# A change to a kernel

A Trainium2 kernel in Tile for eight cores. Each change is traced through the code before it is run; then its result is given, and at the end why.

## The inputs

From the reference program:

~~~python
kernel_name = 'mk_flamingo_gated_d1_seqx_r8_808dc8'
~~~

The reference program's inputs, by name, type and shape, before any split over the cores:

~~~text
x: bfloat16 [2, 512, 128]
ctx_1024: bfloat16 [2, 32, 128]
g_xattn: bfloat16 [1]
g_ffn: bfloat16 [1]
L0_xattn_Wq: bfloat16 [128, 128]
L0_xattn_bq: bfloat16 [128]
L0_xattn_Wk: bfloat16 [128, 128]
L0_xattn_bk: bfloat16 [128]
L0_xattn_Wv: bfloat16 [128, 128]
L0_xattn_bv: bfloat16 [128]
L0_xattn_Wo: bfloat16 [128, 128]
L0_ffn_Wg: bfloat16 [8, 128]
L0_ffn_W1: bfloat16 [8, 128, 512]
L0_ffn_b1: bfloat16 [8, 512]
L0_ffn_W2: bfloat16 [8, 512, 128]
L0_ffn_b2: bfloat16 [8, 128]
~~~

## The kernel

This version passes the check below.

~~~python
import numpy as np
import ml_dtypes
from concourse import mybir
import concourse.bass as bass
BF = mybir.dt.bfloat16
F32 = mybir.dt.float32
U32 = mybir.dt.uint32
ACT = mybir.ActivationFunctionType
ALU = mybir.AluOpType
AX = mybir.AxisListType
ENG = mybir.EngineType
def input_shard_spec():
    return {
        "x": (("core_a",), ("core_b", "hbm"), None),
        "ctx_1024": (("core_a",), None, None),
    }
def kernel(tc, ins, outs):
    with tc.sbuf_pool(name="sb", bufs=1) as sb, tc.psum_pool(name="ps", bufs=1) as ps:
        body(tc, ins, outs, sb, ps)
def body(tc, ins, outs, sb, ps):
    nc = tc.nc
    out = outs[0]
    x, ctx = ins["x"], ins["ctx_1024"]
    Wq, Wk, Wv, Wo = (ins["L0_xattn_" + n] for n in ("Wq", "Wk", "Wv", "Wo"))
    bq, bk, bv = (ins["L0_xattn_" + n] for n in ("bq", "bk", "bv"))
    Wg, W1, b1, W2, b2 = (ins["L0_ffn_" + n] for n in ("Wg", "W1", "b1", "W2", "b2"))
    V, A, P, T, SY = nc.vector, nc.scalar, nc.gpsimd, nc.tensor, nc.sync
    every = [sb.tile([128, 512], BF, name="every%d" % h) for h in range(2)]
    with tc.manual_schedule(engines={ENG.PE, ENG.Activation, ENG.DVE, ENG.Pool, ENG.SP}):
        def S(shape, dt, name):
            return sb.tile(shape, dt, name=name)
        allb = ps.tile([128, 8, 512], F32, name="allb")
        def bank(n, dt, name):
            return allb[:, n] if dt == F32 else allb[:, n].bitcast(dt)
        def mm(o, l, r, start, stop):
            return T.matmul(o, l, r, start=start, stop=stop, skip_group_check=True)
        x_sb = S([128, 128], BF, "x_sb")
        ctx_sb = S([128, 128], BF, "ctx_sb")
        wk_sb, wq_sb, wv_sb, wo_sb = (S([128, 128], BF, n) for n in ("wk_sb", "wq_sb", "wv_sb", "wo_sb"))
        bkc, bqc, bvc = (S([128, 1], BF, n) for n in ("bkc", "bqc", "bvc"))
        gc = S([128, 2], BF, "gc")
        BR = S([128, 512], BF, "BR")
        wg_sb = S([128, 128], BF, "wg_sb")
        b2s = S([128, 128], BF, "b2s")
        w1_sb = S([128, 8, 512], BF, "w1_sb")
        w2_sb = S([128, 8, 4, 128], BF, "w2_sb")
        dummy = S([128, 512], BF, "dummy")
        ident = S([128, 128], BF, "ident")
        perm = S([128, 2, 16, 4], BF, "perm")
        mask16 = S([128, 16], BF, "mask16")
        em = S([128, 4, 16], BF, "em")
        Gx = S([128, 128], BF, "Gx")
        eps, one = S([128, 1], F32, "eps"), S([128, 1], F32, "one")
        A.preload_act_table_set("natural_log_exp_and_others")
        V.memset(dummy[:], 0.0)
        V.memset(ident[:], 0.0)
        V.memset(perm[:], 0.0)
        V.memset(mask16[:], 1.0)
        V.memset(em[:], 1.0)
        V.memset(eps[:], 1e-5)
        V.memset(one[:], 1.0)
        V.memset(ctx_sb[32:64, :], 0.0)
        V.memset(ctx_sb[64:128, :], 0.0)
        V.memset(BR[:], 0.0)
        V.memset(wg_sb[:], 0.0)
        V.memset(b2s[:], 0.0)
        V.memset(Gx[:], 0.0)
        SY.dma_start(out=x_sb[:], in_=x[0])
        SY.dma_start(out=wk_sb[:], in_=Wk[:, :])
        SY.dma_start(out=ctx_sb[0:32, :], in_=ctx[0])
        SY.dma_start(out=wq_sb[:], in_=Wq[:, :])
        SY.dma_start(out=bkc[:], in_=bk[:].unsqueeze(1))
        SY.dma_start(out=bqc[:], in_=bq[:].unsqueeze(1))
        SY.dma_start(out=wv_sb[:], in_=Wv[:, :])
        SY.dma_start(out=gc[:, 0:1], in_=ins["g_xattn"][:].unsqueeze(0).to_broadcast([128, 1]))
        SY.dma_start(out=gc[:, 1:2], in_=ins["g_ffn"][:].unsqueeze(0).to_broadcast([128, 1]))
        SY.dma_start(out=wo_sb[:], in_=Wo[:, :])
        SY.dma_start(out=wg_sb[0:8, :], in_=Wg[:, :])
        SY.dma_start(out=BR[0:8, :], in_=b1[:, :])
        SY.dma_start(out=bvc[:], in_=bv[:].unsqueeze(1))
        for e in range(0, 8, 2):
            SY.dma_start(out=w1_sb[:, e:e + 2, :], in_=W1[e:e + 2].rearrange("e h i -> h e i"))
        SY.dma_start(out=b2s[0:8, :], in_=b2[:, :])
        for e in range(0, 8, 2):
            SY.dma_start(out=w2_sb[:, e:e + 2], in_=W2[e:e + 2].rearrange("e (p c) h -> p e c h", c=4))
        P.affine_select(out=ident[:], in_=ident[:], compare_op=ALU.not_equal, fill=1.0, base=0,
                        pattern=[[-1, 128]], channel_multiplier=1)
        P.affine_select(out=perm[:], in_=perm[:], compare_op=ALU.not_equal, fill=1.0, base=0,
                        pattern=[[-4, 2], [-8, 16], [-1, 4]], channel_multiplier=1)
        permf = perm[:].rearrange("p h a b -> p (h a b)")
        P.affine_select(out=mask16[:], in_=mask16[:], compare_op=ALU.is_ge, fill=0.0, base=0,
                        pattern=[[-8, 16]], channel_multiplier=1)
        P.affine_select(out=mask16[:], in_=mask16[:], compare_op=ALU.is_ge, fill=0.0, base=7,
                        pattern=[[8, 16]], channel_multiplier=-1)
        kmask = S([128, 16, 32], BF, "kmask")
        P.tensor_copy(kmask[:], mask16[:].unsqueeze(2).to_broadcast([128, 16, 32]))
        P.affine_select(out=em[:], in_=em[:], compare_op=ALU.is_ge, fill=0.0, base=0,
                        pattern=[[128, 4], [-32, 16]], channel_multiplier=1)
        P.affine_select(out=em[:], in_=em[:], compare_op=ALU.is_ge, fill=0.0, base=31,
                        pattern=[[-128, 4], [32, 16]], channel_multiplier=-1)
        ef = S([128, 4, 16, 8], BF, "ef")
        for j in range(4):
            P.tensor_copy(ef[:, j], em[:, j].unsqueeze(2).to_broadcast([128, 16, 8]))
        tgx, tgf = S([128, 1], F32, "tgx"), S([128, 1], F32, "tgf")
        P.tensor_scalar(tgx[:], gc[:, 0:1], 30.0, None, op0=ALU.min)
        P.tensor_scalar(tgf[:], gc[:, 1:2], 30.0, None, op0=ALU.min)
        cent = S([128, 128], BF, "cent")
        V.tensor_scalar(cent[:], ident[:], -1.0 / 128, None, op0=ALU.add)
        iota = S([128, 8], F32, "iota")
        P.iota(iota[:], pattern=[[1, 8]], base=0, channel_multiplier=0, allow_small_or_imprecise_dtypes=True)
        wb = bank(7, F32, "wb")
        def warm(k, n=512):
            for _ in range(k):
                mm(wb[:, 0:n], dummy[:, 0:128], dummy[:, 0:n], True, True)
        def sel(r, n):
            return ident[:, r:r + 1].to_broadcast([128, n])
        b1v = BR[:].rearrange("e (p c) -> e p c", c=4)
        hbank = (6, 7, 2, 3, 4, 0, 1, 5)
        groups = ((0, 1), (2, 3, 4), (5, 6), (7,))
        hp = {e: allb[:, b] for e, b in enumerate(hbank)}
        started = set()
        def prefill(e, cs=(0, 1, 2, 3)):
            for c in cs:
                mm(hp[e][:, 128 * c:128 * c + 128], b1v[:, :, c], sel(e, 128), e not in started, False)
                started.add(e)
        warm(4)
        warm(2, 128)
        st1 = S([128, 6], F32, "st1")
        V.bn_stats(st1[:], x_sb[:])
        mv1 = S([128, 2], F32, "mv1")
        V.bn_aggr(mv1[:], st1[:])
        ln1 = S([128, 1], F32, "ln1")
        r1 = S([128, 1], BF, "r1")
        xc = S([128, 128], BF, "xc")
        V.tensor_scalar(xc[:], x_sb[:], mv1[:, 0:1], None, op0=ALU.subtract)
        t0 = bank(0, BF, "t0")
        T.transpose(t0[:, 0:128], wk_sb[:], ident[:])
        warm(1, 128)
        t1 = bank(3, BF, "t1")
        T.transpose(t1[:, 0:128], ctx_sb[:], ident[:])
        wkT = S([128, 128], BF, "wkT")
        A.activation(ln1[:], mv1[:, 1:2], ACT.Ln, bias=eps[:])
        A.copy(wkT[:], t0[:, 0:128])
        A.activation(r1[:], ln1[:], ACT.Exp, scale=-0.5)
        t3 = bank(1, F32, "t3")
        mm(t3[:, 0:128], xc[:], permf, True, True)
        warm(2, 128)
        t2 = bank(2, BF, "t2")
        T.transpose(t2[:, 0:128], wq_sb[:], ident[:])
        ctxT = S([128, 4, 32], BF, "ctxT")
        V.tensor_copy(ctxT[:], t1[:, 0:32].unsqueeze(1).to_broadcast([128, 4, 32]))
        wqT = S([128, 128], BF, "wqT")
        V.tensor_copy(wqT[:], t2[:, 0:128])
        xcT = S([128, 128], BF, "xcT")
        A.copy(xcT[:], t3[:, 0:128])
        kt = bank(0, F32, "kt")
        mm(kt[:, 0:32], wkT[:], ctxT[:, 0], True, True)
        rb = bank(4, F32, "rb")
        mm(rb[:, 0:128], r1[:].to_broadcast([128, 128]), permf, True, True)
        warm(3, 128)
        ktb = S([128, 32], BF, "ktb")
        A.activation(ktb[:], kt[:, 0:32], ACT.Identity, bias=bkc[:])
        rbs = S([128, 128], F32, "rbs")
        A.copy(rbs[:], rb[:, 0:128])
        q0 = bank(1, F32, "q0")
        mm(q0[:, 0:128], wqT[:], xcT[:], True, True)
        warm(3, 128)
        KB = S([128, 16, 32], BF, "KB")
        KBf = KB[:].rearrange("p h m -> p (h m)")
        def mask_k(i):
            V.tensor_tensor(KB[:, 8 * i:8 * i + 8], ktb[:].unsqueeze(1).to_broadcast([128, 8, 32]),
                            kmask[:, 8 * i:8 * i + 8], op=ALU.mult)
        mask_k(0)
        qT = S([128, 128], BF, "qT")
        V.tensor_tensor(qT[:], q0[:, 0:128], rbs[:], op=ALU.mult)
        mask_k(1)
        sA, sB = bank(2, F32, "sA"), bank(3, F32, "sB")
        sTA, sTB = bank(0, F32, "sTA"), bank(4, F32, "sTB")
        bqb = bqc[:].to_broadcast([128, 128])
        nm = S([128, 16], BF, "nm")
        pT = S([128, 512], BF, "pT")
        v4 = bank(6, F32, "v4")
        v4b = S([128, 128], BF, "v4b")
        A.activation(tgx[:], tgx[:], ACT.Exp, scale=2.0)
        for i, s in enumerate((sA, sB)):
            mm(s[:, 0:256], bqb, KBf[:, 256 * i:256 * i + 256], True, False)
            mm(s[:, 0:256], qT[:], KBf[:, 256 * i:256 * i + 256], False, True)
            if i == 0:
                t5 = bank(5, BF, "t5")
                T.transpose(t5[:, 0:128], wv_sb[:], ident[:])
                wvT = S([128, 128], BF, "wvT")
                A.copy(wvT[:], t5[:, 0:128])
            V.tensor_reduce(nm[:, 8 * i:8 * i + 8], s[:, 0:256].rearrange("p (h m) -> p h m", h=8), AX.X, ALU.max,
                            negate=True)
        for i, s in enumerate((sTA, sTB)):
            for j in range(2):
                k = 256 * i + 128 * j
                mm(s[:, 128 * j:128 * j + 128], KBf[:, k:k + 128], bqb, j == 0, False)
                mm(s[:, 128 * j:128 * j + 128], KBf[:, k:k + 128], qT[:], False, False)
                if i == 1 and j == 0:
                    mm(v4[:, 0:128], ctxT[:].rearrange("p j m -> p (j m)"), wvT[:], True, True)
        A.activation(tgx[:], tgx[:], ACT.Ln, bias=one[:])
        A.activation(tgx[:], tgx[:], ACT.Exp, scale=-1.0)
        A.copy(v4b[:], v4[:, 0:128])
        VB = S([128, 4, 128], BF, "VB")
        V.tensor_tensor(VB[:], v4b[:].unsqueeze(1).to_broadcast([128, 4, 128]),
                        ef[:].rearrange("p j h d -> p j (h d)"), op=ALU.mult)
        P.tensor_scalar(tgx[:], tgx[:], -2.0, 1.0, op0=ALU.mult, op1=ALU.add)
        for i, s in enumerate((sTA, sTB)):
            for h in range(8):
                p = 32 * (h % 4)
                T.matmul(s[p:p + 32, 128 * (h // 4):128 * (h // 4) + 128],
                         nm[:, 8 * i + h:8 * i + h + 1].to_broadcast([128, 32]), ident[:], start=False, stop=True,
                         tile_position=(0, p), skip_group_check=True)
            A.activation(pT[:, 256 * i:256 * i + 256], s[:, 0:256], ACT.Exp, scale=8 ** -0.5)
        xw = bank(5, F32, "xw")
        xtp, wgp, wop = xw[:, 384:512], xw[:, 0:64].bitcast(BF), xw[:, 128:384]
        T.transpose(wgp, wg_sb[:], ident[:])
        mm(xtp, x_sb[:], permf, True, False)
        mm(wop[:, 0:128], wo_sb[:], cent[:], False, False)
        mm(wop[:, 128:256], wo_sb[:], ident[:], False, False)
        wgT = S([128, 8], BF, "wgT")
        V.tensor_copy(wgT[:], wgp[:, 0:8])
        xT = S([128, 128], BF, "xT")
        prefill(1)
        x2c, x2r = bank(0, F32, "x2c"), bank(1, F32, "x2r")
        V.memset(x2c[:, 128:129], (128 * 1e-5) ** 0.5)
        A.activation(tgf[:], tgf[:], ACT.Exp, scale=2.0)
        smp, otp = bank(2, F32, "smp"), bank(3, F32, "otp")
        cw, b1c = S([128, 8], BF, "cw"), S([128, 8], F32, "b1c")
        for j in range(4):
            mm(smp[:, 0:128], ef[:, j].rearrange("p h d -> p (h d)"), pT[:, 128 * j:128 * j + 128], j == 0, j == 3)
        mm(v4[:, 256:264], cent[:], wgT[:], False, True)
        mm(v4[:, 272:280], b1v[:, :, 0], ident[:, 0:8], False, True)
        for j in range(4):
            mm(otp[:, 0:128], VB[:, j], pT[:, 128 * j:128 * j + 128], j == 0, j == 3)
        woT = S([128, 264], BF, "woT")
        V.tensor_scalar(woT[:, 0:256], wop[:, 0:256], tgx[:], None, op0=ALU.mult)
        V.tensor_copy(cw[:], v4[:, 256:264])
        V.tensor_copy(xT[:], xtp)
        lsm = S([128, 128], F32, "lsm")
        A.activation(lsm[:], smp[:, 0:128], ACT.Ln)
        rsm = S([128, 128], F32, "rsm")
        A.activation(rsm[:], lsm[:], ACT.Exp, scale=-1.0)
        A.activation(tgf[:], tgf[:], ACT.Ln, bias=one[:])
        A.activation(tgf[:], tgf[:], ACT.Exp, scale=-1.0)
        P.tensor_scalar(tgf[:], tgf[:], -2.0, 1.0, op0=ALU.mult, op1=ALU.add)
        hg = S([128, 1], F32, "hg")
        P.tensor_scalar(hg[:], tgf[:], 0.5, None, op0=ALU.mult)
        prefill(4)
        mm(v4[:, 264:272], wo_sb[:], cw[:], False, True)
        V.tensor_scalar(woT[:, 256:264], v4[:, 264:272], tgx[:], None, op0=ALU.mult)
        bvb = bvc[:].to_broadcast([128, 128])
        x2t = x2r[:, 256:384]
        mm(x2c[:, 0:128], xT[:], cent[:], True, False)
        mm(x2r[:, 0:128], xT[:], ident[:], True, False)
        mm(x2r[:, 128:136], xT[:], cw[:], False, False)
        mm(x2t, cent[:], xT[:], False, False)
        mm(x2c[:, 0:128], bvb, woT[:, 0:128], False, False)
        mm(x2t, woT[:, 0:128], bvb, False, False)
        prefill(2, (0, 1))
        mm(x2r[:, 0:136], bvb, woT[:, 128:264], False, False)
        oT = S([128, 128], BF, "oT")
        V.tensor_tensor(oT[:], otp[:, 0:128], rsm[:], op=ALU.mult)
        V.tensor_copy(b1c[:], v4[:, 272:280])
        mm(x2c[:, 0:128], oT[:], woT[:, 0:128], False, True)
        mm(x2r[:, 0:136], oT[:], woT[:, 128:264], False, False)
        mm(x2t, woT[:, 0:128], oT[:], False, True)
        prefill(2, (2, 3))
        sq = S([128, 129], F32, "sq")
        ss = S([128, 1], F32, "ss")
        A.activation(sq[:], x2c[:, 0:129], ACT.Square, accum_out=ss[:])
        lg = S([128, 8], F32, "lg")
        V.tensor_copy(lg[:], x2r[:, 128:136])
        x2ts = S([128, 128], F32, "x2ts")
        V.tensor_copy(x2ts[:], x2t)
        top = S([128, 8], F32, "top")
        V.max(top[:], lg[:])
        x2s = S([128, 128], F32, "x2s")
        V.tensor_copy(x2s[:], x2r[:, 0:128])
        ln2 = S([128, 1], F32, "ln2")
        r2 = S([128, 1], BF, "r2")
        A.activation(ln2[:], ss[:], ACT.Ln, scale=1.0 / 128)
        A.activation(r2[:], ln2[:], ACT.Exp, scale=-0.5)
        A.preload_act_table_set("gelu_and_others")
        prefill(3)
        prefill(0)
        prefill(7, (1, 2, 3))
        rb2 = hp[7][:, 0:128]
        mm(rb2, r2[:].to_broadcast([128, 128]), ident[:], False, True)
        prefill(5)
        prefill(6)
        idx = S([128, 8], U32, "idx")
        V.max_index(idx[:], top[:], lg[:])
        dl, dr = S([128, 1], F32, "dl"), S([128, 1], F32, "dr")
        V.tensor_scalar(dl[:], top[:, 0:1], top[:, 1:2], -0.5, op0=ALU.subtract, op1=ALU.mult)
        idf = S([128, 2], F32, "idf")
        V.tensor_copy(idf[:], idx[:, 0:2])
        xmT = S([128, 128], BF, "xmT")
        V.tensor_tensor(xmT[:], rb2, x2ts[:], op=ALU.mult)
        V.tensor_tensor(dr[:], dl[:], r2[:], op=ALU.mult)
        m1, md, ms, G0, G = (S([128, 8], F32, n) for n in ("m1", "md", "ms", "G0", "G"))
        V.tensor_scalar(m1[:], iota[:], idf[:, 0:1], None, op0=ALU.is_equal)
        V.scalar_tensor_tensor(md[:], iota[:], idf[:, 1:2], m1[:], op0=ALU.is_equal, op1=ALU.subtract)
        V.scalar_tensor_tensor(ms[:], iota[:], idf[:, 1:2], m1[:], op0=ALU.is_equal, op1=ALU.add)
        th = S([128, 1], F32, "th")
        A.activation(th[:], dr[:], ACT.Tanh)
        V.scalar_tensor_tensor(G0[:], md[:], th[:], ms[:], op0=ALU.mult, op1=ALU.add)
        V.tensor_scalar(G[:], G0[:], hg[:], None, op0=ALU.mult)
        V.tensor_scalar(Gx[:, 0:8], G0[:], hg[:], None, op0=ALU.mult)
        hT = {}
        def up(e):
            w1v = w1_sb[:, e, :].rearrange("k (p c) -> k p c", c=4)
            for c in range(4):
                mm(hp[e][:, 128 * c:128 * c + 128], w1v[:, :, c], xmT[:], False, c == 3)
        def gelu(g):
            h = S([128, len(g), 512], BF, "hT%d" % g[0])
            b, st = hbank[g[0]], hbank[g[1]] - hbank[g[0]] if len(g) > 1 else 1
            A.activation(h[:], allb[:, b:b + st * (len(g) - 1) + 1:st], ACT.Gelu)
            for i, e in enumerate(g):
                hT[e] = h[:, i]
        acc = {}
        mine = S([128, 128], BF, "mine")
        ob = {}
        def exp(e):
            ob[e] = hp[e if e < 7 else 0]
            for c in range(4):
                mm(ob[e][:, 0:128], hT[e][:, 128 * c:128 * c + 128], w2_sb[:, e, c], c == 0, c == 3)
        def gate(e, k):
            na = S([128, 128], F32, "acc%d" % e)
            V.scalar_tensor_tensor(na[:], ob[e][:, 0:128], G[:, e:e + 1], acc[k][:], op0=ALU.mult, op1=ALU.add)
            acc[k] = na
        V.tensor_copy(rb2, b1c[:, 7:8].to_broadcast([128, 128]))
        GT, b2c = S([128, 128], BF, "GT"), S([128, 128], F32, "b2c")
        acc["a"], acc["b"] = x2s, b2c
        up(0)
        up(1)
        gelu(groups[0])
        up(2)
        up(3)
        up(4)
        gelu(groups[1])
        up(5)
        exp(0)
        gtp = hp[1][:, 448:512].bitcast(BF)
        T.transpose(gtp, Gx[:], ident[:])
        gate(0, "a")
        exp(1)
        V.tensor_copy(GT[:], gtp)
        gate(1, "a")
        up(6)
        gelu(groups[2])
        up(7)
        gelu(groups[3])
        b2p = hp[0][:, 128:256]
        mm(b2p, GT[:], b2s[:], False, True)
        V.tensor_copy(b2c[:], b2p)
        for e, k in ((2, "a"), (3, "b"), (4, "a"), (5, "b"), (6, "a"), (7, "b")):
            exp(e)
            gate(e, k)
        V.tensor_tensor(mine[:], acc["a"][:], acc["b"][:], op=ALU.add)
    with tc.collective(replica_groups=[list(range(8))], shared_outs=[e[:] for e in every], sems=2) as cc:
        for h in range(2):
            n = cc.remote_dma_broadcast_einops(every[h][:], mine[64 * h:64 * h + 64, :], remote_sem=cc.sems[h],
                                               repeat="R (a b) f -> S (R a) (b f)", sizes={"b": 4})
        for h in range(2):
            cc.wait_inc(cc.sems[h], n, acquire=[every[h][:]])
    of = out[:, :, :].flatten().rearrange("(p h f) -> h p f", p=128, h=2)
    nc.sync.dma_start(out=of[0], in_=every[0][:])
    nc.scalar.dma_start(out=of[1], in_=every[1][:])
~~~

## The check

Each version is built for the chip and then run in the instruction-level simulator with its race detector on. The run must end, and the outputs must be finite and agree with the reference within bounds. A version can fail by a data race, a semaphore race, a deadlock, NaN or inf, wrong values, a read of memory that it has not written, or a refusal by the build. The simulator fills memory that was never written with NaN and refuses most reads of bytes that still belong to an earlier tile. Tile gives a tile its slot at its first write; tiles of one tag take their slots in the order in which the code first writes them, while other ready work may be reordered; a deadlock over slots is found when the kernel is built.

## Change 1, to the kernel above

~~~diff
--- before.py
+++ after.py
@@ -39,6 +39,7 @@
         wk_sb, wq_sb, wv_sb, wo_sb = (S([128, 128], BF, n) for n in ("wk_sb", "wq_sb", "wv_sb", "wo_sb"))
         bkc, bqc, bvc = (S([128, 1], BF, n) for n in ("bkc", "bqc", "bvc"))
         gc = S([128, 2], BF, "gc")
+        b17 = S([128, 4], BF, "b17")
         BR = S([128, 512], BF, "BR")
         wg_sb = S([128, 128], BF, "wg_sb")
         b2s = S([128, 128], BF, "b2s")
@@ -59,6 +60,8 @@
         V.memset(em[:], 1.0)
         V.memset(eps[:], 1e-5)
         V.memset(one[:], 1.0)
+        mhalf = S([128, 1], F32, "mhalf")
+        V.memset(mhalf[:], -0.5)
         V.memset(ctx_sb[32:64, :], 0.0)
         V.memset(ctx_sb[64:128, :], 0.0)
         V.memset(BR[:], 0.0)
@@ -81,6 +84,7 @@
         for e in range(0, 8, 2):
             SY.dma_start(out=w1_sb[:, e:e + 2, :], in_=W1[e:e + 2].rearrange("e h i -> h e i"))
         SY.dma_start(out=b2s[0:8, :], in_=b2[:, :])
+        SY.dma_start(out=b17[:], in_=b1[7].rearrange("(p c) -> p c", c=4))
         for e in range(0, 8, 2):
             SY.dma_start(out=w2_sb[:, e:e + 2], in_=W2[e:e + 2].rearrange("e (p c) h -> p e c h", c=4))
         P.affine_select(out=ident[:], in_=ident[:], compare_op=ALU.not_equal, fill=1.0, base=0,
@@ -106,7 +110,7 @@
         P.tensor_scalar(tgf[:], gc[:, 1:2], 30.0, None, op0=ALU.min)
         cent = S([128, 128], BF, "cent")
         V.tensor_scalar(cent[:], ident[:], -1.0 / 128, None, op0=ALU.add)
-        iota = S([128, 8], F32, "iota")
+        iota = S([128, 8], U32, "iota")
         P.iota(iota[:], pattern=[[1, 8]], base=0, channel_multiplier=0, allow_small_or_imprecise_dtypes=True)
         wb = bank(7, F32, "wb")
         def warm(k, n=512):
@@ -115,8 +119,7 @@
         def sel(r, n):
             return ident[:, r:r + 1].to_broadcast([128, n])
         b1v = BR[:].rearrange("e (p c) -> e p c", c=4)
-        hbank = (6, 7, 2, 3, 4, 0, 1, 5)
-        groups = ((0, 1), (2, 3, 4), (5, 6), (7,))
+        hbank = (7, 4, 2, 6, 3, 0, 5, 1)
         hp = {e: allb[:, b] for e, b in enumerate(hbank)}
         started = set()
         def prefill(e, cs=(0, 1, 2, 3)):
@@ -222,7 +225,7 @@
         wgT = S([128, 8], BF, "wgT")
         V.tensor_copy(wgT[:], wgp[:, 0:8])
         xT = S([128, 128], BF, "xT")
-        prefill(1)
+        prefill(0)
         x2c, x2r = bank(0, F32, "x2c"), bank(1, F32, "x2r")
         V.memset(x2c[:, 128:129], (128 * 1e-5) ** 0.5)
         A.activation(tgf[:], tgf[:], ACT.Exp, scale=2.0)
@@ -247,7 +250,7 @@
         P.tensor_scalar(tgf[:], tgf[:], -2.0, 1.0, op0=ALU.mult, op1=ALU.add)
         hg = S([128, 1], F32, "hg")
         P.tensor_scalar(hg[:], tgf[:], 0.5, None, op0=ALU.mult)
-        prefill(4)
+        prefill(1)
         mm(v4[:, 264:272], wo_sb[:], cw[:], False, True)
         V.tensor_scalar(woT[:, 256:264], v4[:, 264:272], tgx[:], None, op0=ALU.mult)
         bvb = bvc[:].to_broadcast([128, 128])
@@ -269,96 +272,85 @@
         prefill(2, (2, 3))
         sq = S([128, 129], F32, "sq")
         ss = S([128, 1], F32, "ss")
-        A.activation(sq[:], x2c[:, 0:129], ACT.Square, accum_out=ss[:])
+        A.activation(sq[:], x2c[:, 0:129], ACT.Square, scale=128 ** -0.5, accum_out=ss[:])
         lg = S([128, 8], F32, "lg")
         V.tensor_copy(lg[:], x2r[:, 128:136])
         x2ts = S([128, 128], F32, "x2ts")
         V.tensor_copy(x2ts[:], x2t)
         top = S([128, 8], F32, "top")
         V.max(top[:], lg[:])
-        x2s = S([128, 128], F32, "x2s")
-        V.tensor_copy(x2s[:], x2r[:, 0:128])
-        ln2 = S([128, 1], F32, "ln2")
         r2 = S([128, 1], BF, "r2")
-        A.activation(ln2[:], ss[:], ACT.Ln, scale=1.0 / 128)
-        A.activation(r2[:], ln2[:], ACT.Exp, scale=-0.5)
+        P.tensor_tensor(r2[:], ss[:], mhalf[:], op=ALU.pow)
         A.preload_act_table_set("gelu_and_others")
         prefill(3)
-        prefill(0)
-        prefill(7, (1, 2, 3))
-        rb2 = hp[7][:, 0:128]
+        prefill(4)
+        prefill(6, (1, 2, 3))
+        rb2 = hp[6][:, 0:128]
         mm(rb2, r2[:].to_broadcast([128, 128]), ident[:], False, True)
         prefill(5)
-        prefill(6)
         idx = S([128, 8], U32, "idx")
         V.max_index(idx[:], top[:], lg[:])
         dl, dr = S([128, 1], F32, "dl"), S([128, 1], F32, "dr")
         V.tensor_scalar(dl[:], top[:, 0:1], top[:, 1:2], -0.5, op0=ALU.subtract, op1=ALU.mult)
-        idf = S([128, 2], F32, "idf")
-        V.tensor_copy(idf[:], idx[:, 0:2])
+        m12 = S([128, 2, 8], F32, "m12")
+        V.tensor_tensor(m12[:], iota[:].unsqueeze(1).to_broadcast([128, 2, 8]),
+                        idx[:, 0:2].unsqueeze(2).to_broadcast([128, 2, 8]), op=ALU.is_equal)
+        V.tensor_tensor(dr[:], dl[:], r2[:], op=ALU.mult)
         xmT = S([128, 128], BF, "xmT")
         V.tensor_tensor(xmT[:], rb2, x2ts[:], op=ALU.mult)
-        V.tensor_tensor(dr[:], dl[:], r2[:], op=ALU.mult)
-        m1, md, ms, G0, G = (S([128, 8], F32, n) for n in ("m1", "md", "ms", "G0", "G"))
-        V.tensor_scalar(m1[:], iota[:], idf[:, 0:1], None, op0=ALU.is_equal)
-        V.scalar_tensor_tensor(md[:], iota[:], idf[:, 1:2], m1[:], op0=ALU.is_equal, op1=ALU.subtract)
-        V.scalar_tensor_tensor(ms[:], iota[:], idf[:, 1:2], m1[:], op0=ALU.is_equal, op1=ALU.add)
+        mh = S([128, 2, 8], F32, "mh")
+        V.tensor_scalar(mh[:], m12[:], hg[:], None, op0=ALU.mult)
+        md, ms, G = (S([128, 8], F32, n) for n in ("md", "ms", "G"))
+        V.tensor_tensor(md[:], mh[:, 1], mh[:, 0], op=ALU.subtract)
+        V.tensor_tensor(ms[:], mh[:, 1], mh[:, 0], op=ALU.add)
         th = S([128, 1], F32, "th")
         A.activation(th[:], dr[:], ACT.Tanh)
-        V.scalar_tensor_tensor(G0[:], md[:], th[:], ms[:], op0=ALU.mult, op1=ALU.add)
-        V.tensor_scalar(G[:], G0[:], hg[:], None, op0=ALU.mult)
-        V.tensor_scalar(Gx[:, 0:8], G0[:], hg[:], None, op0=ALU.mult)
+        V.scalar_tensor_tensor(Gx[:, 0:8], md[:], th[:], ms[:], op0=ALU.mult, op1=ALU.add)
+        V.scalar_tensor_tensor(G[:], md[:], th[:], ms[:], op0=ALU.mult, op1=ALU.add)
+        V.tensor_copy(rb2, b1c[:, 6:7].to_broadcast([128, 128]))
         hT = {}
         def up(e):
             w1v = w1_sb[:, e, :].rearrange("k (p c) -> k p c", c=4)
+            hT[e] = S([128, 512], BF, "hT%d" % e)
             for c in range(4):
-                mm(hp[e][:, 128 * c:128 * c + 128], w1v[:, :, c], xmT[:], False, c == 3)
-        def gelu(g):
-            h = S([128, len(g), 512], BF, "hT%d" % g[0])
-            b, st = hbank[g[0]], hbank[g[1]] - hbank[g[0]] if len(g) > 1 else 1
-            A.activation(h[:], allb[:, b:b + st * (len(g) - 1) + 1:st], ACT.Gelu)
-            for i, e in enumerate(g):
-                hT[e] = h[:, i]
-        acc = {}
+                mm(hp[e][:, 128 * c:128 * c + 128], w1v[:, :, c], xmT[:], e == 7 and c == 0, c == 3)
+            if e < 7:
+                A.activation(hT[e][:], hp[e][:], ACT.Gelu)
+                return
+            for c in range(4):
+                k = slice(128 * c, 128 * c + 128)
+                A.activation(hT[e][:, k], hp[e][:, k], ACT.Gelu, bias=b17[:, c:c + 1])
+        acc = [x2r[:, 0:128]]
         mine = S([128, 128], BF, "mine")
-        ob = {}
-        def exp(e):
-            ob[e] = hp[e if e < 7 else 0]
+        GT = S([128, 128], BF, "GT")
+        gtp = x2r[:, 384:512]
+        def down(e):
+            o = hp[e if e < 7 else 0][:, 0:128]
             for c in range(4):
-                mm(ob[e][:, 0:128], hT[e][:, 128 * c:128 * c + 128], w2_sb[:, e, c], c == 0, c == 3)
-        def gate(e, k):
-            na = S([128, 128], F32, "acc%d" % e)
-            V.scalar_tensor_tensor(na[:], ob[e][:, 0:128], G[:, e:e + 1], acc[k][:], op0=ALU.mult, op1=ALU.add)
-            acc[k] = na
-        V.tensor_copy(rb2, b1c[:, 7:8].to_broadcast([128, 128]))
-        GT, b2c = S([128, 128], BF, "GT"), S([128, 128], F32, "b2c")
-        acc["a"], acc["b"] = x2s, b2c
+                mm(o, hT[e][:, 128 * c:128 * c + 128], w2_sb[:, e, c], c == 0, c == 3)
+            na = mine if e == 7 else S([128, 128], F32, "acc%d" % e)
+            return o, na
+        def gate(e, o, na):
+            V.scalar_tensor_tensor(na[:], o, G[:, e:e + 1], acc[0], op0=ALU.mult, op1=ALU.add)
+            acc[0] = na[:]
         up(0)
         up(1)
-        gelu(groups[0])
         up(2)
+        mm(gtp, Gx[:], ident[:], False, True)
+        V.tensor_copy(GT[:], gtp)
         up(3)
+        d0 = down(0)
+        mm(x2r[:, 0:128], GT[:], b2s[:], False, True)
+        gate(0, *d0)
         up(4)
-        gelu(groups[1])
+        gate(1, *down(1))
         up(5)
-        exp(0)
-        gtp = hp[1][:, 448:512].bitcast(BF)
-        T.transpose(gtp, Gx[:], ident[:])
-        gate(0, "a")
-        exp(1)
-        V.tensor_copy(GT[:], gtp)
-        gate(1, "a")
+        gate(2, *down(2))
         up(6)
-        gelu(groups[2])
+        gate(3, *down(3))
         up(7)
-        gelu(groups[3])
-        b2p = hp[0][:, 128:256]
-        mm(b2p, GT[:], b2s[:], False, True)
-        V.tensor_copy(b2c[:], b2p)
-        for e, k in ((2, "a"), (3, "b"), (4, "a"), (5, "b"), (6, "a"), (7, "b")):
-            exp(e)
-            gate(e, k)
-        V.tensor_tensor(mine[:], acc["a"][:], acc["b"][:], op=ALU.add)
+        for e in range(4, 8):
+            gate(e, *down(e))
     with tc.collective(replica_groups=[list(range(8))], shared_outs=[e[:] for e in every], sems=2) as cc:
         for h in range(2):
             n = cc.remote_dma_broadcast_einops(every[h][:], mine[64 * h:64 * h + 64, :], remote_sem=cc.sems[h],
~~~

### Trace

1. Hunks in order.
- New tile `b17` [128,4] BF.
- New tile `mhalf` [128,1] F32, with a memset to -0.5.
- A DMA of `b1[7]` into `b17`.
- `iota` becomes U32.
- `hbank` becomes (7,4,2,6,3,0,5,1) and `groups` goes.
- `prefill(1)` becomes `prefill(0)` (bank 7), and `prefill(4)` becomes `prefill(1)` (bank 4).
- Square gains `scale=128 ** -0.5`. `x2s`, `ln2` and the Ln/Exp pair go. `r2` comes from a Pool `pow`.
- Prefills then run 3, 4, 6 (c 1..3), 5 on banks 6, 3, 5, 0. `rb2` is bank 5, columns 0:128.
- The gate mask goes through `m12` and `mh`. `Gx` and `G` are each written once.
- `up` contains the gelu, with expert 7 in bank 1. `gtp` and the b2 product live in bank 1. The chain starts at `acc = [x2r[:, 0:128]]`, and `mine` is written by gate 7.

2. Who writes `b17` and `mhalf` before they are read? `SY.dma_start(out=b17[:], in_=b1[7].rearrange("(p c) -> p c", c=4))` fills all 128x4 elements. Element (p,c) is b1[7,4p+c]. `up(7)` puts hidden unit 4p+c on partition p of column block c, so `bias=b17[:, c:c + 1]` matches. `V.memset(mhalf[:], -0.5)` covers its tile. Both names are written before use.

3. Is the variance unchanged? Column 128 of `x2c` holds sqrt(128e-5). Scaled by 128^-0.5 and squared it is 1e-5, and the other 128 columns sum to the mean square. So `ss` is variance plus eps, and `ss` to the power -0.5 is the old `r2`. Its operands `ss`, `mhalf` and `r2` are all in SBUF, so Pool touches no PSUM. The Trainium skill does not say whether Pool takes `pow`, so a small doubt remains there.

4. Do the reassigned banks overwrite something live? Tile orders accesses by tensor and bank, and every engine follows the written order, so the written order is what counts.
- Bank 7 (expert 0) held only `warm` output.
- Bank 4 (expert 1) held `sTB`, which the second `A.activation(pT...)` reads before `prefill(1)`.
- Bank 6 (expert 3) held `v4`. Its last reads are the copies to `woT[:, 256:264]` and `b1c`, both written before `prefill(3)`.
- Bank 3 (expert 4) held `otp`, read into `oT` earlier.
- Bank 5 (expert 6) held `wop` and `xtp`, read into `woT` and `xT`.
- Bank 0 (expert 5) held `x2c`, read by Square first.
No live value is lost.

5. Are the written bits right in bank 5? `prefill(6, (1, 2, 3))` starts with start=True at c=1, which clears the bank. `mm(rb2, ..., False, True)` then finds clear bits, overwrites columns 0:128 and sets them. `xmT` reads `rb2`. Then `V.tensor_copy(rb2, b1c[:, 6:7]...)` places b1[6,4p] there. `up(6)` adds onto it, because the bits stay set under a VectorE write. The column index 6 agrees with the expert.

6. Bank 1 is the crowded one. `mm(x2r[:, 0:128], xT[:], ident[:], True, False)` clears the bank. Later writes cover 0:136 and 256:384, so 384:512 has clear bits. `mm(gtp, Gx[:], ident[:], False, True)` overwrites there, giving Gx transposed. `mm(x2r[:, 0:128], GT[:], b2s[:], False, True)` finds set bits and adds the gated b2 to the residual. Rows 8..127 of `b2s` and columns 8..127 of `Gx` are zero from the memsets. `up(7)` starts with `e == 7 and c == 0` true and clears bank 1, but only after `gate(0, *d0)`, the last read of `x2r`. Its c=1..3 matmuls then overwrite on clear bits. The bits are consistent.

7. Do the gate masks still agree? `m12[:,0]` is iota==idx0 and `m12[:,1]` is iota==idx1, over eight columns. With `mh` scaled by `hg`, `md*th+ms` is the old `G0*hg`. `dr` is still -0.5(top0-top1)r2. Comparing U32 values 0..7 is exact in fp32. The broadcasts have shape [128,2,8] on both sides. The values hold.

8. The expert loop: `up(0)` writes bank 7 and its gelu reads it. `down(0)` restarts bank 7 columns 0:128 after that read. `gate(3)` handles bank 6 while `up(6)` uses bank 5. At e=7, `o = hp[0]` is bank 7 again, whose last reader was gate 0. Each wait points to an earlier instruction, so no cycle forms. Gate 7 writes `mine` in BF, as the collective expects.

9. Where do the operands of gate 0 live? The line is `V.scalar_tensor_tensor(na[:], o, G[:, e:e + 1], acc[0], op0=ALU.mult, op1=ALU.add)`. On the first trip `o` is `hp[0][:, 0:128]`, PSUM bank 7, and `acc[0]` is `x2r[:, 0:128]`, PSUM bank 1. `G` is an SBUF pointer scalar and does not count. So this VectorE instruction takes two tensor inputs from PSUM. The Trainium skill's PSUM page allows at most one, and says that with two the chip reads the second as zeros without an error.

10. Does any other line save it? The old code had `V.tensor_copy(x2s[:], x2r[:, 0:128])` and used `x2s` as the chain's start; that copy is deleted. On the middle trip e=3, `acc[0]` is the SBUF tile `acc2`, which is legal. At e=7 it is `acc6`, also SBUF. Only gate 0 breaks the rule, and it does so on every schedule. If zeros were read, the residual `x2` and the b2 term would vanish from every output.

11. Other VectorE instructions: `xmT` has `rb2` in PSUM and `x2ts` in SBUF. `m12`, `md`, `ms`, `Gx` and `G` use SBUF only. `V.tensor_copy(GT[:], gtp)` has one PSUM input.

12. Weighing: arithmetic, written bits, bank reuse and order all hold. The one certain fault is gate 0 with both tensor inputs in PSUM. It is static in the operands, so a builder that checks operand placement would meet it first and refuse the kernel. If it is not checked, wrong values follow where the zero read is modelled, or a pass where it is not. The printed lines do not show which of these the builder does. The forecast is a refusal at the build, with real doubt left.

Verdict before the run: the build refuses it (chance of passing: 36 in 100).

### Result

The version was refused by the build.

~~~text
AssertionError: scalar_tensor_tensor: in0 and in1 cannot both be in PSUM; an instruction reads at most one non-scalar input from PSUM (copy one to SBUF first)
~~~

## Trying a fix

Step 9 found this fault: in the message, `in0` is `o`, PSUM bank 7, and `in1` is `acc[0]`, `x2r[:, 0:128]` in bank 1, at gate 0. The repair copies the residual to SBUF, after the gated b2 matmul so that its term is kept.

~~~diff
--- before.py
+++ after.py
@@ -321,5 +321,6 @@
                 k = slice(128 * c, 128 * c + 128)
                 A.activation(hT[e][:, k], hp[e][:, k], ACT.Gelu, bias=b17[:, c:c + 1])
-        acc = [x2r[:, 0:128]]
+        x2s = S([128, 128], F32, "x2s")
+        acc = [x2s[:]]
         mine = S([128, 128], BF, "mine")
         GT = S([128, 128], BF, "GT")
@@ -342,4 +343,5 @@
         d0 = down(0)
         mm(x2r[:, 0:128], GT[:], b2s[:], False, True)
+        V.tensor_copy(x2s[:], x2r[:, 0:128])
         gate(0, *d0)
         up(4)
~~~

Gate 0 then has one PSUM tensor input, `o`, and every later gate already takes an SBUF accumulator. The copy follows the b2 matmul and precedes `up(7)`, which clears bank 1, so residual and b2 both survive. It costs one small SBUF tile of 512 bytes per partition. The refusal came before any run, so the Pool `pow` and the U32 comparison remain untested in value; that is the main doubt. Chance of passing: 84 in 100.

The patched version passed the check.

The run confirms that the builder accepts gate 0 with one PSUM tensor input and that the outputs agree with the reference; the patched version was not run on a chip. The patch cures the fault. It gives up the chain's direct start in PSUM and brings back one VectorE copy, which gate 0 waits for. Copying `o` to SBUF for gate 0 would be another place to mend.

## Why change 1 failed

The rule is on the Trainium skill's PSUM page: a VectorE instruction may take at most one tensor input from PSUM, and pointer scalars do not count. Before the change, `V.tensor_copy(x2s[:], x2r[:, 0:128])` and `V.tensor_copy(b2c[:], b2p)` kept the gates within it, since the "a" chain started at `x2s` and the "b" chain at `b2c`, both SBUF tiles. The build refuses the failing version, so no program exists.

The trace in hindsight. The forecast of a refusal was right. Step 9 decided it, and step 10 confined the fault to the first gate. Step 12 left open whether the builder checks operand placement; the message settles that it does. Step 3's doubt about Pool `pow` is settled for the build and the simulator, since the patched version keeps that line and passes.

Step 6's "Later writes cover 0:136 and 256:384" holds: after the clearing matmul, `x2r[:, 128:136]`, `x2t` (256:384) and `x2r[:, 0:136]` are written, so 384:512 keeps clear bits.

To carry over. When a change removes a copy from PSUM to SBUF and lets a VectorE instruction read the PSUM slice directly, check where its other tensor input lives, first trip of the loop included, as at most one may be in PSUM.
